# A change to a kernel

A Trainium2 kernel in raw Bass. Each change is traced through the code before it is run; then its result is given, and at the end why.

## The inputs

From the reference program:

~~~python
kernel_name = 'mk_lm_tower_d2_tok_ids1024_r4_724232'
~~~

The reference program's inputs, by name, type and shape:

~~~text
x: int32 [8, 256]
L0_tok_symbol_table: float32 [250, 256]
L0_tok_level_emb: float32 [4, 256]
L0_tok_prec_emb: float32 [7, 256]
L0_tok_scale_weights: float32 [5]
L0_tok_freq_adjust: float32 [128]
L0_tok_comb_weights: float32 [5]
L0_attn_w: float32 [256]
L0_attn_u: float32 [256]
L0_attn_mix_k: float32 [256]
L0_attn_mix_v: float32 [256]
L0_attn_mix_r: float32 [256]
L0_attn_Wk: float32 [256, 256]
L0_attn_Wv: float32 [256, 256]
L0_attn_Wr: float32 [256, 256]
L0_attn_Wo: float32 [256, 256]
L0_ffn_w1: float32 [1024, 256]
L0_ffn_conv_w: float32 [1024, 1, 3]
L0_ffn_conv_b: float32 [1024]
L0_ffn_w2: float32 [256, 1024]
L1_attn_w_attn: float32 [256, 768]
L1_attn_b_attn: float32 [768]
L1_attn_w_proj: float32 [256, 256]
L1_attn_b_proj: float32 [256]
L1_ffn_clip_x: float32 [1]
L1_ffn_clip_down: float32 [1]
L1_ffn_w_gate: float32 [704, 256]
L1_ffn_w_up: float32 [704, 256]
L1_ffn_w_down: float32 [256, 704]
~~~

## The kernel

This version passes the check below. Parts that the changes do not touch are left out, as marked.

~~~python
from contextlib import ExitStack
import numpy as np
import concourse.bass as bass
from concourse import mybir
F32, BF16, I32 = mybir.dt.float32, mybir.dt.bfloat16, mybir.dt.int32
ALU, ACT, AX = mybir.AluOpType, mybir.ActivationFunctionType, mybir.AxisListType
P = 128
B, S, D = 8, 256, 256
TT = S // P
DC = D // P
V = 250
HID, HC = 1024, 8
H, HD = 16, 16
SLOT = 32
QC = H * SLOT // P
FF, FC = 704, 6
CH = 4
NCAND = 8 * CH
ROWS = H * TT
NEWTON = 4
MAGIC = 12582912.0
NEG = -1e30
EPS = 1e-5
ATTN_SCALE = 0.25
TWO_PI_HI, TWO_PI_MID, TWO_PI_LO = 6.28125, 0.0019350051879882812, 3.0199157663e-07
class Chain:
    def __init__(self, eng, sem):
        self.eng, self.sem, self.base, self.n, self.total = eng, sem, 0, 0, 0
    def enter(self, i, per, times):
        self.total += self.n
        self.base = self.total + i * per
        self.n, self.per, self.times = 0, per, times
    def leave(self):
        assert self.n == self.per, (self.n, self.per)
        self.total += self.per * self.times
        self.base, self.n = self.total, 0
    def inc(self, ins):
        ins.then_inc(self.sem, 1)
        self.n += 1
    def sync(self):
        self.eng.wait_ge(self.sem, self.base + self.n)
    def step(self, ins):
        self.inc(ins)
        self.sync()
    def sync_apart(self, scratch):
        self.sync()
        self.inc(self.eng.memset(scratch, 0.0))
DEBUG = None
def tower(nc, d, out):
    ctx = ExitStack()
    with ctx:
        def sb(name, shape, dt=F32):
            return ctx.enter_context(nc.sbuf_tensor(name, shape, dt))
        def sem(name):
            return ctx.enter_context(nc.semaphore(name))
        bank = [ctx.enter_context(nc.psum_tensor(f"bank{i}", [P, 512], F32)) for i in range(8)]
        class Arena:
            def __init__(self, tensor):
                self.tensor, self.at = tensor, 0
            def take(self, shape, dt=F32):
                n = int(np.prod(shape))
                words = n if dt == F32 else n // 2
                ap = self.tensor[:, self.at:self.at + words]
                self.at += words
                assert self.at <= self.tensor.shape[1], self.at
                if dt != F32:
                    ap = ap.bitcast(dt)
                if len(shape) > 1:
                    names = " ".join(f"d{i}" for i in range(len(shape)))
                    ap = ap.rearrange(f"p ({names}) -> p {names}", **{f"d{i}": n for i, n in enumerate(shape)})
                return ap
            def back(self, at=0):
                self.at = at
        ident = sb("ident", [P, P])
        ident16 = sb("ident16", [P, P], BF16)
        mask_qk = sb("mask_qk", [P, 2, P], BF16)
        iota = sb("iota", [P, 8])
        ones = sb("ones", [P, P])
        wait_scratch = sb("wait_scratch", [P, 16])
        neg_half = sb("neg_half", [P, TT])
# ... lines 81 to 95 left out
        h3 = sb("h3", [P, B * TT, D])
        xn4 = sb("xn4", [P, B * TT, D])
        work = sb("work", [P, 19872])
        room = Arena(work)
        stats = sb("stats", [P, TT, 6])
        mv = sb("mv", [P, TT, 2])
        veps = sb("veps", [P, TT])
        rstd = sb("rstd", [P, TT])
        xn = sb("xn", [P, TT, D])
# ... lines 105 to 146 left out
        b_proj = sb("b_proj", [P, D])
# ... lines 148 to 155 left out
        cdiff = room.take([2, ROWS, NCAND])
        csum = room.take([ROWS, 8])
        creset = room.take([ROWS, 8])
        crow = room.take([ROWS, 8])
        tau = room.take([ROWS])
        tstep = room.take([4, ROWS])
        ntau = room.take([QC, TT, 4, SLOT])
        PT = room.take([2, 4, 3 * P])
        yT = room.take([QC, S])
        sums = sb("sums", [P, B])
        amax4 = sb("amax4", [P, B + 4])
        room.back()
        gus = sb("gus", [P, 2, FC])
        guinv = sb("guinv", [P, 2, FC])
        guq = room.take([2, FC, D], BF16)
        gusx = sb("gusx", [P, 2, FC])
        ds = sb("ds", [P, 2, DC])
        wguT = sb("wguT", [P, DC, 2 * FC * P], BF16)
        wdT = sb("wdT", [P, FC, D], BF16)
# ... lines 175 to 177 left out
        glob = sb("glob", [P, 8])
        room.back()
        gated = room.take([FC, B * S])
        TB = 512
# ... lines 182 to 186 left out
        NTB = B * S // TB
# ... lines 188 to 238 left out
        g_var = sem("g_var")
        g_rstd = sem("g_rstd")
        g_xn = sem("g_xn")
        g_xT = sem("g_xT")
        g_xTs = sem("g_xTs")
        g_q = sem("g_q")
        g_k = sem("g_k")
        g_v = sem("g_v")
        g_qs = sem("g_qs")
        g_ks = sem("g_ks")
        g_vs = sem("g_vs")
        g_s = sem("g_s")
        g_z = sem("g_z")
        g_tau = sem("g_tau")
        g_tauT = sem("g_tauT")
        g_qtau = sem("g_qtau")
        g_st = sem("g_st")
        g_p = sem("g_p")
        g_y = sem("g_y")
        g_ys = sem("g_ys")
        g_o = sem("g_o")
        g_h = sem("g_h")
        w_q8 = sem("w_q8")
        w_q8T = sem("w_q8T")
        w_q8s = sem("w_q8s")
        i_col = sem("i_col")
        i_row = sem("i_row")
        i_max = sem("i_max")
        i_all = sem("i_all")
# ... lines 268 to 280 left out
        LD_TOK, LD_W = 16 * 13, 16 * 16
        @block.sync
        def _(sp):
            for dst, src in ((tok8[:], d["x"]),
                             (tok_bc[:], d["x"].rearrange("b s -> (b s)").partition_broadcast(P)),
                             (small[:, 0:5], d["comb"].partition_broadcast(P)),
                             (small[:, 5:10], d["scale"].partition_broadcast(P)),
                             (iota[:], d["iota"]),
                             (sym[:], d["sym"].rearrange("c p n -> p c n")),
                             (lev[:], d["lev"]), (prec[:], d["prec"]), (prec_sel[:], d["prec_sel"]),
                             (freqs[:, 0, :], d["freq"].partition_broadcast(P)),
                             (freqs[:, 1, :], d["math_freq"].partition_broadcast(P)),
                             (pe, d["pe"]), (ident[:], d["ident"])):
                sp.dma_start(dst, src).then_inc(ld_tok, 16)
            for dst, src in ((cols[:], d["cols"]), (wkvr[:], d["wkvr"]), (ident16[:], d["ident16"]),
                             (mask_qk[:], d["mask_qk"]), (w1f[:], d["w1"]), (w2f[:], d["w2"]),
                             (conv[:], d["conv"]), (wguf, d["wgu"]), (wdf[:], d["wd"]),
                             (clips[:], d["clips"].partition_broadcast(P)), (wqkv[:], d["wqkv"]),
                             (bqk[:], d["bqk"]), (v_bias[:], d["v_bias"].partition_broadcast(P)),
                             (wproj[:], d["wproj"]), (b_proj[:], d["b_proj"].partition_broadcast(P)),
                             (inv_k[:], d["inv_k"])):
                sp.dma_start(dst, src).then_inc(ld_w, 16)
            sp.wait_ge(lvl_done, 1)
            for j in range(4):
                sp.dma_start(lv_row[j:j + 1, :], lv8[:, 6, :]).then_inc(lvl_moved, 16)
            out_v = out.rearrange("b (t p) n -> p (b t) n", p=P)
            for tb in range(NTB):
                sp.wait_ge(j_out, tb + 1)
                sp.dma_start(out_v[:, 4 * tb:4 * tb + 4, :], outb[:, tb % 2]).then_inc(stored[tb % 2], 16)
            for half in stored:
                sp.wait_ge(half, 16 * (NTB // 2))
        @block.gpsimd
        def _(pool):
            pool.memset(neg_half[:], -0.5).then_inc(ones_set, 1)
            pool.wait_ge(ones_set, 1)
            with pool.Fori(0, B) as b:
                pool.wait_ge(a_var, b + 1)
                pool.tensor_tensor(rstd[:], veps[:], neg_half[:], ALU.pow).then_inc(a_rstd, 1)
            with pool.Fori(0, B) as b:
                pool.wait_ge(f_var, b + 1)
                pool.tensor_tensor(rstd[:], veps[:], neg_half[:], ALU.pow).then_inc(f_rstd, 1)
            with pool.Fori(0, 2 * B) as b:
                pool.wait_ge(g_var, b + 1)
                pool.tensor_tensor(rstd[:], veps[:], neg_half[:], ALU.pow).then_inc(g_rstd, 1)
        @block.scalar
        def _(act):
            c = Chain(act, act_chain)
            act.wait_ge(sm_in, 1)
            act.activation(small[:, 0:10], small[:, 0:10], ACT.Exp).then_inc(sm_exp, 1)
            act.wait_ge(ld_w, LD_W)
            act.activation(wneg[:], cols[:, 0, :], ACT.Exp).then_inc(wexp, 1)
# ... lines 332 to 349 left out
                for m in range(HC):
                    tap = act.activation(cv[:, m, :], hidT[:, m, 1:S + 1], ACT.Identity,
                                         bias=conv[:, m, 3:4], scale=conv[:, m, 1:2])
                tap.then_inc(f_tap, 1)
                act.wait_ge(f_conv, b + 1)
                act.activation(cv[:], cv[:], ACT.Silu).then_inc(f_silu, 1)
            with act.Fori(0, B) as b:
                act.wait_ge(g_xT, b + 1)
                act.activation(xTg[:], bank[0][:].rearrange("p (c s) -> p c s", c=DC), ACT.Copy)\
                   .then_inc(g_xTs, 1)
                for first, ready, dst, scale, done in ((1, g_q, qT, ATTN_SCALE, g_qs), (3, g_k, kT_s, 1.0, g_ks)):
                    act.wait_ge(ready, b + 1)
                    for m in range(QC):
                        ins = act.activation(dst[:, m, :], bank[first + m // 2][:, (m % 2) * S:(m % 2 + 1) * S],
                                             ACT.Identity, bias=bqk[:, first // 2, m:m + 1], scale=scale)
                    ins.then_inc(done, 1)
                for n in range(H):
                    act.wait_ge(g_s, b * H + (n + 1))
                    act.activation(z[:, n, :], bank[n % 8][:, 0:3 * P], ACT.Copy).then_inc(g_z, 1)
                for n in range(H):
                    act.wait_ge(g_st, b * H + (n + 1))
                    if n >= 8:
                        act.wait_ge(g_y, b * QC + (n // 4 - 1))
                    act.activation(PT[:, (n // 4) % 2, n % 4, :], bank[2 + n % 4][:, 0:3 * P], ACT.Relu)\
                       .then_inc(g_p, 1)
                    if n % 4 == 3:
                        m = n // 4
                        act.wait_ge(g_y, b * QC + (m + 1))
                        act.activation(yT[:, m, :], bank[6 + m % 2][:, 0:S], ACT.Copy).then_inc(g_ys, 1)
            act.activation(clips[:], clips[:], ACT.Exp, scale=-1.0).then_inc(clip_exp, 1)
            with act.Fori(0, NTB) as tb:
                act.wait_ge(i_xT, tb + 1)
                for m in range(DC):
                    ins = act.activation(xq4T[:, m, :], bank[m][:], ACT.Identity, bias=iota[:, 3:4])
                ins.then_inc(i_xTs, 1)
                for m in range(FC):
                    act.wait_ge(i_g, tb * FC + (m + 1))
# ... lines 387 to 391 left out
        def _(pe_):
# ... lines 393 to 433 left out
            pe_.wait_ge(f_sum, 1)
            pe_.matmul(bank[7][:, 0:2], ones[:], wsum[:, 0:2], start=True, stop=True).then_inc(f_mean, 1)
            pe_.wait_ge(w_q8, 1)
            for c in range(DC):
# ... lines 438 to 477 left out
                pe_.wait_ge(f_hq, b + 1)
                for t in range(TT):
                    for m in range(HC):
                        mm = pe_.matmul(bank[1][:, t * D:(t + 1) * D], hq[:, m, t * P:(t + 1) * P],
                                        w2q[:, m, :], start=(m == 0), stop=(m == HC - 1))
                mm.then_inc(f_o, 1)
            with pe_.Fori(0, B) as b:
                pe_.wait_ge(g_xn, b + 1)
                for t in range(TT):
                    for c in range(DC):
                        mm = pe_.transpose(bank[0][:, c * S + t * P:c * S + (t + 1) * P],
                                           xn[:, t, c * P:(c + 1) * P], ident[:])
                mm.then_inc(g_xT, 1)
                pe_.wait_ge(g_xTs, b + 1)
                for first, j, done in ((1, 0, g_q), (3, 1, g_k)):
                    for m in range(QC):
                        for c in range(DC):
                            mm = pe_.matmul(bank[first + m // 2][:, (m % 2) * S:(m % 2 + 1) * S],
                                            wqkv[:, j, c, m * P:(m + 1) * P], xTg[:, c, :],
                                            start=(c == 0), stop=(c == DC - 1))
                    mm.then_inc(done, 1)
                for t in range(TT):
                    for c in range(DC):
                        mm = pe_.matmul(bank[5 + t][:], xTg[:, c, t * P:(t + 1) * P], wqkv[:, 2, c, :],
                                        start=(c == 0), stop=(c == DC - 1))
                mm.then_inc(g_v, 1)
                pe_.wait_ge(g_qs, b + 1)
                pe_.wait_ge(g_ks, b + 1)
                for m in range(QC):
                    if m == 1:
                        pe_.wait_ge(g_vs, b + 1)
                    if m >= 2:
                        pe_.wait_ge(g_z, b * H + 4 * (m - 1))
                    for j in range(4):
                        r, o = slice(SLOT * j, SLOT * j + HD), bank[(4 * m + j) % 8]
                        pe_.matmul(o[:, 0:P], qT[r, m, 0:P], kT_s[r, m, 0:P], start=True, stop=False,
                                   skip_group_check=True)
                        pe_.matmul(o[:, P:3 * P], qT[r, m, P:2 * P], kT_s[r, m, :], start=False, stop=False,
                                   skip_group_check=True)
                    for j in range(4):
                        o = bank[(4 * m + j) % 8]
                        pe_.matmul(o[:, 0:P], ident16[:], mask_qk[:, 0, :], start=False, stop=False,
                                   skip_group_check=True)
                        pe_.matmul(o[:, 2 * P:3 * P], ident16[:], mask_qk[:, 0, :], start=False, stop=True,
                                   skip_group_check=True).then_inc(g_s, 1)
                pe_.wait_ge(g_tau, b + 1)
                for m in range(QC):
                    for t in range(TT):
                        mm = pe_.transpose(bank[m // 2][:, (m % 2) * S + t * P:(m % 2) * S + (t + 1) * P],
                                           ntau[:, m, t].rearrange("p j n -> p (j n)"), ident[:])
                mm.then_inc(g_tauT, 1)
                pe_.wait_ge(g_qtau, b + 1)
                def weights(m):
                    for j in range(4):
                        r, o = slice(SLOT * j, SLOT * j + HD + 1), bank[2 + j]
                        if m >= 1:
                            pe_.wait_ge(g_p, b * H + (4 * (m - 1) + j + 1))
                        pe_.matmul(o[:, 0:2 * P], kT_s[r, m, 0:P], qtau[r, m, :], start=True, stop=False,
                                   skip_group_check=True)
                        pe_.matmul(o[:, 2 * P:3 * P], kT_s[r, m, P:2 * P], qtau[r, m, P:2 * P], start=False,
                                   stop=False, skip_group_check=True)
                    for j in range(4):
                        o = bank[2 + j]
                        pe_.matmul(o[:, 0:P], ident16[:], mask_qk[:, 1, :], start=False, stop=False,
                                   skip_group_check=True)
                        pe_.matmul(o[:, 2 * P:3 * P], ident16[:], mask_qk[:, 1, :], start=False, stop=True,
                                   skip_group_check=True).then_inc(g_st, 1)
                def values(m):
                    if m >= 2:
                        pe_.wait_ge(g_ys, b * QC + (m - 1))
                    for j in range(4):
                        n = 4 * m + j
                        pe_.wait_ge(g_p, b * H + (n + 1))
                        o = bank[6 + m % 2][SLOT * j:SLOT * (j + 1), :]
                        pe_.matmul(o[:, 0:2 * P], vA[:, 0, n * SLOT:(n + 1) * SLOT], PT[:, m % 2, j, 0:2 * P],
                                   start=True, stop=False, skip_group_check=True)
                        mm = pe_.matmul(o[:, P:2 * P], vA[:, 1, n * SLOT:(n + 1) * SLOT],
                                        PT[:, m % 2, j, 2 * P:3 * P], start=False, stop=True,
                                        skip_group_check=True)
                    mm.then_inc(g_y, 1)
                weights(0)
                for m in range(1, QC):
                    weights(m)
                    values(m - 1)
                values(QC - 1)
                pe_.wait_ge(g_ys, b * QC + QC)
                for t in range(TT):
                    for m in range(QC):
                        mm = pe_.matmul(bank[0][:, t * D:(t + 1) * D], yT[:, m, t * P:(t + 1) * P],
                                        wproj[:, m, :], start=(m == 0), stop=(m == QC - 1))
                mm.then_inc(g_o, 1)
            def turn(n):
                pe_.wait_ge(i_col, n)
                pe_.transpose(bank[7][0:1, 0:P], glob[:, 3:4], ident[:]).then_inc(i_row, 1)
                pe_.wait_ge(i_max, n)
                pe_.matmul(bank[7][:, P:P + 1], ones[0:1, :], glob[0:1, 1:2], start=True, stop=True)\
                   .then_inc(i_all, 1)
            turn(1)
            with pe_.Fori(0, NTB) as tb:
                pe_.wait_ge(i_x, tb + 1)
                for t in range(4):
# ... lines 579 to 602 left out
        def _(dve):
            c = Chain(dve, dve_chain)
            step, inc, sync = c.step, c.inc, c.sync
            waited = wait_scratch[:, 0:1]
            inc(dve.memset(ones[:], 1.0))
            inc(dve.memset(xT[:], 0.0))
# ... lines 609 to 622 left out
            step(dve.tensor_tensor_scan(lv8[:, 3, :], lv8[:, 2, :], lv8[:, 1, :], 0.0, ALU.min, ALU.max))
            dve.tensor_tensor(lv8[:, 6, :], lv8[:, 3, :], lv8[:, 1, :], ALU.subtract).then_inc(lvl_done, 1)
            for g in (0, 5):
                step(dve.tensor_reduce(small[:, 10:11], small[:, g:g + 5], AX.X, ALU.max))
# ... lines 627 to 645 left out
            pi32 = float(np.nextafter(np.float32(np.pi), np.float32(0)))
            dve.tensor_scalar(arg, arg, pi32, -pi32, ALU.min, ALU.max).then_inc(arg_ready, 1)
            dve.wait_ge(sm_exp, 1)
            for g in (0, 5):
# ... lines 650 to 674 left out
            dve.wait_ge(lvl_moved, 64)
            dve.tensor_scalar(oh_lv[:], lv_row, iota[0:4, 0:1], None, ALU.is_equal).then_inc(tab_ready, 1)
            dve.wait_ge(wexp, 1)
            step(dve.tensor_scalar(wneg[:], wneg[:], -1.0, None, ALU.mult))
            for m in range(DC):
                step(dve.tensor_scalar(decay[:, m, :], xT[:, m, 1:S + 1], wneg[:, m:m + 1], None, ALU.add))
            PER_A = 25
            with dve.Fori(0, B) as b:
                c.enter(b, PER_A, B)
                tok = tok_bc[:, bass.ds(b * S, S)]
                inc(dve.tensor_scalar(onehot[:, 0, :], tok, iota[:, 0:1], None, ALU.is_equal))
                dve.tensor_scalar(onehot[:, 1, :], tok, iota[:, 1:2], None, ALU.is_equal).then_inc(a_onehot, 1)
                hb = h[:, bass.ds(b * TT, TT), :]
                dve.wait_ge(a_emb, b + 1)
                inc(dve.tensor_tensor(hb, bank[0][:].rearrange("p (t n) -> p t n", t=TT), posn[:], ALU.add))
                c.sync_apart(waited)
                for t in range(TT):
                    inc(dve.bn_stats(stats[:, t, :], h[:, bass.ds(b * TT + t, 1), :]))
                c.sync_apart(waited)
                for t in range(TT):
                    inc(dve.bn_aggr(mv[:, t, :], stats[:, t, :]))
                sync()
                dve.tensor_scalar(veps[:], mv[:, :, 1], EPS, None, ALU.add).then_inc(a_var, 1)
                dve.wait_ge(a_rstd, b + 1)
                for t in range(TT):
# ... lines 700 to 719 left out
                t1.then_inc(a_t[0], 1)
                dve.tensor_tensor(e2[:], kT, o_s[:, :, 1:S + 1], ALU.subtract).then_inc(a_t[1], 1)
                for m in range(DC):
                    inc(dve.scalar_tensor_tensor(no[:, m, :], kT[:, m, :], cols[:, 1, m:m + 1],
                                                 o_s[:, m, 0:S], ALU.add, ALU.max))
                sync()
                dve.tensor_tensor(e3[:], o_s[:, :, 0:S], no[:], ALU.subtract).then_inc(a_t[2], 1)
                for m in range(DC):
                    t4 = dve.scalar_tensor_tensor(e4[:, m, :], kT[:, m, :], cols[:, 1, m:m + 1],
# ... lines 729 to 758 left out
            dve.tensor_reduce(wsum[:, 1:2], w2f[:], AX.XY, ALU.add,
                              apply_absolute_value=True).then_inc(f_sum, 1)
            dve.wait_ge(f_mean, 1)
            step(dve.tensor_scalar(wsum[:, 2:4], bank[7][:, 0:2], 1.0 / (HID * D), 1e-5, ALU.mult, ALU.max))
# ... lines 763 to 779 left out
            for m in range(DC):
                step(dve.tensor_scalar(wdf[:, m, :], wdf[:, m, :], ds[:, 1, m:m + 1], MAGIC, ALU.mult, ALU.add))
            dve.tensor_scalar(wdq, wdf[:], MAGIC, 127.0, ALU.subtract, ALU.min).then_inc(w_q8, 1)
            dve.wait_ge(w_q8T, 1)
            for m in range(DC):
# ... lines 785 to 789 left out
            PER_F = 27
            with dve.Fori(0, B) as b:
                c.enter(b, PER_F, B)
                hb = h[:, bass.ds(b * TT, TT), :]
                for t in range(TT):
                    inc(dve.bn_stats(stats[:, t, :], h[:, bass.ds(b * TT + t, 1), :]))
                c.sync_apart(waited)
                for t in range(TT):
                    inc(dve.bn_aggr(mv[:, t, :], stats[:, t, :]))
                sync()
                dve.tensor_scalar(veps[:], mv[:, :, 1], EPS, None, ALU.add).then_inc(f_var, 1)
                dve.wait_ge(f_rstd, b + 1)
                for t in range(TT):
# ... lines 803 to 814 left out
                sync()
                dve.tensor_scalar(xq[:], xn[:], MAGIC, 127.0, ALU.subtract, ALU.min).then_inc(f_xq, 1)
                dve.wait_ge(f_dqr, b + 1)
                for g in range(4):
# ... lines 819 to 834 left out
                dve.tensor_reduce(cmax[:], cv[:].rearrange("p m s -> p s m"), AX.X, ALU.max,
                                  apply_absolute_value=True).then_inc(f_cmax, 1)
                dve.wait_ge(f_cmaxT, b + 1)
                step(dve.tensor_reduce(amax[:], bank[2][:, 0:S].rearrange("p (t s) -> p t s", t=TT), AX.X,
                                       ALU.max))
                step(dve.tensor_scalar(amax[:], amax[:], 1e-5, 1.0 / 127.0, ALU.max, ALU.mult))
                dve.reciprocal(qscale[:], amax[:]).then_inc(f_s2, 1)
                inc(dve.tensor_scalar(dq[:], amax[:], wsum[:, 3:4], None, ALU.mult))
                dve.wait_ge(f_s2r, b + 1)
                step(dve.tensor_tensor(cv[:], cv[:], bank[3][:, 0:S].unsqueeze(1).broadcast_to([P, HC, S]),
                                       ALU.mult))
                step(dve.tensor_scalar(cv[:], cv[:], MAGIC, None, ALU.add))
                dve.tensor_scalar(hq[:], cv[:], MAGIC, 127.0, ALU.subtract, ALU.min).then_inc(f_hq, 1)
                dve.wait_ge(f_o, b + 1)
                for t in range(TT):
# ... lines 850 to 856 left out
            inc(dve.tensor_copy(crow, inv_k[:, 0:1, :].broadcast_to([P, ROWS, 8])))
            inc(dve.tensor_copy(creset, inv_k[:, 1:2, :].broadcast_to([P, ROWS, 8])))
            ready = dve.memset(amax4[:], 0.0)
            inc(ready)
            sync()
            flat = lambda ap: ap.rearrange("p a b -> p (a b)")
            over = lambda ap: ap.unsqueeze(2).broadcast_to([P, ROWS, NCAND])
            def norm(src, dst, i, n, base):
                for t in range(TT):
                    inc(dve.bn_stats(stats[:, t, :], src[:, bass.ds(i * TT + t, 1), :]))
                c.sync_apart(waited)
                for t in range(TT):
                    inc(dve.bn_aggr(mv[:, t, :], stats[:, t, :]))
                sync()
                dve.tensor_scalar(veps[:], mv[:, :, 1], EPS, None, ALU.add).then_inc(g_var, 1)
                dve.wait_ge(g_rstd, i * 2 + (n + 1))
                for t in range(TT):
                    ins = dve.tensor_scalar(dst(t), src[:, bass.ds(i * TT + t, 1), :], mv[:, t, 0:1],
                                            rstd[:, t:t + 1], ALU.subtract, ALU.mult)
                return ins
            PER_G = 49
            with dve.Fori(0, B) as b:
                c.enter(b, PER_G, B)
                hb = h[:, bass.ds(b * TT, TT), :]
                norm(h, lambda t: xn[:, t, :], b, 0, 0).then_inc(g_xn, 1)
                dve.wait_ge(g_v, b + 1)
                inc(dve.tensor_tensor(hb, hb, b_proj[:].unsqueeze(1).broadcast_to([P, TT, D]), ALU.add))
                for t in range(TT):
                    ins = dve.tensor_tensor(vA[:, t, :], bank[5 + t][:], v_bias[:], ALU.add)
                ins.then_inc(g_vs, 1)
                for n in range(H):
                    if n % 2 == 0:
                        dve.wait_ge(g_z, b * H + (n + 2))
                        dve.memset(wait_scratch[:, n // 2 + 1:n // 2 + 2], 0.0)
                    for t, part in ((0, z[:, n, 0:P]), (1, z[:, n, P:3 * P])):
                        strided = part.rearrange("p (k c) -> p c k", c=CH)
                        for j in range(CH):
                            mx = dve.max(cand[:, 2 * n + t, 8 * j:8 * j + 8], strided[:, j, :])
                inc(mx)
                sync()
# ... lines 897 to 904 left out
                for _ in range(NEWTON):
                    step(dve.tensor_tensor(cdiff[:, 0], cand, over(tau), ALU.subtract))
                    inc(dve.tensor_scalar(cdiff[:, 1], cdiff[:, 0], 0.0, None, ALU.is_gt))
                    step(dve.tensor_scalar(cdiff[:, 0], cdiff[:, 0], 0.0, None, ALU.max))
                    step(dve.tensor_reduce(tstep[:, 0:2, :], cdiff, AX.X, ALU.add))
                    step(dve.reciprocal(tstep[:, 2, :], tstep[:, 1, :]))
                    step(dve.scalar_tensor_tensor(tstep[:, 0, :], tstep[:, 0, :], 1.0, tstep[:, 2, :],
                                                  ALU.subtract, ALU.mult))
                    step(dve.tensor_tensor(tau, tau, tstep[:, 0, :], ALU.add))
                dve.tensor_scalar(ntau[:, :, :, :, HD].rearrange("p m t j -> p m j t"),
                                  tau.rearrange("p (m j t) -> p m j t", m=QC, j=4), -1.0, None,
                                  ALU.mult).then_inc(g_tau, 1)
                dve.wait_ge(g_tauT, b + 1)
                for k in range(2):
                    ins = dve.tensor_tensor(qtau[:, 2 * k:2 * k + 2, :], qT[:, 2 * k:2 * k + 2, :],
                                            bank[k][:].rearrange("p (m s) -> p m s", m=2), ALU.add)
                ins.then_inc(g_qtau, 1)
                dve.wait_ge(g_ys, b * QC + QC)
                dve.tensor_reduce(sums[:, bass.ds(b, 1)], yT, AX.XY, ALU.max)
                dve.wait_ge(g_o, b + 1)
                step(dve.tensor_tensor(h3[:, bass.ds(b * TT, TT), :], hb,
                                       bank[0][:].rearrange("p (t n) -> p t n", t=TT), ALU.add))
                c.sync_apart(waited)
                inc(norm(h3, lambda t: xn4[:, bass.ds(b * TT + t, 1), :], b, 1, 0))
                sync()
                dve.tensor_reduce(amax4[:, bass.ds(b, 1)], xn4[:, bass.ds(b * TT, TT), :], AX.XY, ALU.max,
                                  apply_absolute_value=True).then_inc(g_h, 1)
                c.leave()
            dve.wait_ge(clip_exp, 1)
            dve.wait_ge(g_h, B)
            step(dve.tensor_scalar(clips[:], clips[:], 1.0, None, ALU.add))
            step(dve.reciprocal(clips[:], clips[:]))
            step(dve.tensor_scalar(clips[:], clips[:], 1.0 / 127.0, None, ALU.mult))
            def everywhere(n, src):
                step(dve.tensor_reduce(glob[:, 0:1], src, AX.X, ALU.max))
                dve.tensor_copy(glob[:, 3:4], glob[:, 0:1]).then_inc(i_col, 1)
                dve.wait_ge(i_row, n)
                dve.tensor_reduce(glob[0:1, 1:2], bank[7][0:1, 0:P], AX.X, ALU.max).then_inc(i_max, 1)
                dve.wait_ge(i_all, n)
                step(dve.tensor_copy(glob[:, 2:3], bank[7][:, P:P + 1]))
            everywhere(1, amax4[:, 0:B])
            step(dve.tensor_tensor(glob[:, 4:5], glob[:, 2:3], clips[:, 0:1], ALU.mult))
            step(dve.reciprocal(glob[:, 5:6], glob[:, 4:5]))
            step(dve.tensor_scalar(gusx[:], gus[:], glob[:, 4:5], None, ALU.mult))
            PER_I = 2
            with dve.Fori(0, NTB) as tb:
                c.enter(tb, PER_I, NTB)
                step(dve.tensor_scalar(xr, xn4[:, bass.ds(tb * 4, 4), :], glob[:, 5:6], 127.0, ALU.mult, ALU.min))
                dve.tensor_scalar(xr, xr, -128.0, MAGIC, ALU.max, ALU.add).then_inc(i_x, 1)
                for m in range(FC):
                    dve.wait_ge(i_u, tb * FC + (m + 1))
# ... lines 956 to 967 left out
            step(dve.tensor_scalar(ds_row[:], ds_row[:], glob[:, 6:7], None, ALU.mult))
            def unload(tb):
                dve.wait_ge(j_o, tb + 1)
                if tb >= 2:
                    dve.wait_ge(stored[tb % 2], 16 * (tb // 2))
                ob = outb[:, tb % 2]
                for k in range(2):
                    inc(dve.tensor_tensor(ob[:, 2 * k:2 * k + 2, :],
                                          bank[2 * (tb % 2) + k][:].rearrange("p (t n) -> p t n", t=2),
                                          ds_row[:].unsqueeze(1).broadcast_to([P, 2, D]), ALU.mult))
                sync()
                dve.tensor_tensor(ob, ob, h3[:, 4 * tb:4 * tb + 4, :], ALU.add).then_inc(j_out, 1)
            for tb in range(NTB):
                gt = gated[:, :, tb * TB:(tb + 1) * TB]
                step(dve.tensor_scalar(gt, gt, glob[:, 7:8], 127.0, ALU.mult, ALU.min))
                step(dve.tensor_scalar(gt, gt, -128.0, MAGIC, ALU.max, ALU.add))
                if tb >= 1:
                    dve.wait_ge(j_o, tb)
                dve.tensor_scalar(gq, gt, MAGIC, None, ALU.subtract).then_inc(j_gq, 1)
                if tb >= 1:
                    unload(tb - 1)
            unload(NTB - 1)
def _chunks(a, n=P):
    return np.ascontiguousarray(a.reshape(-1, n, a.shape[-1]).transpose(1, 0, 2))
def _constants():
    import ml_dtypes
    pos = np.arange(S, dtype=np.float32)
# ... lines 995 to 999 left out
    base = (np.float32(1.0) / np.float32(10000.0) ** (np.arange(half, dtype=np.float32) / np.float32(half)))
# ... lines 1001 to 1004 left out
    iota = np.zeros((P, 8), np.float32)
# ... lines 1006 to 1019 left out
    }
def _padded(a, axis, n=SLOT):
    a = np.moveaxis(a, axis, -1)
    out = np.zeros(a.shape[:-1] + (H, n), a.dtype)
    out[..., :HD] = a.reshape(a.shape[:-1] + (H, HD))
    return np.moveaxis(out.reshape(a.shape[:-1] + (H * n,)), -1, axis)
def _layout_late(i):
    w, bias = i["L1_attn_w_attn"], i["L1_attn_b_attn"]
    parts = [_padded(w[:, k * D:(k + 1) * D], 1) for k in range(3)]
# ... lines 1029 to 1040 left out
    }
def _layout(i):
    sym = np.zeros((2, P, D), np.float32)
    sym.reshape(2 * P, D)[:V] = i["L0_tok_symbol_table"]
# ... lines 1045 to 1055 left out
def kernel(**inputs):
# ... lines 1057 to 1061 left out
    for name, a in {**_layout(host), **_constants()}.items():
        a = np.ascontiguousarray(a)
        arrays[f"in_{name}"] = a
        d[name] = nc.dram_tensor(f"in_{name}", a.shape, mybir.dt.from_np(a.dtype), kind="ExternalInput").ap()
    out = nc.dram_tensor("out_0", (B, S, D), F32, kind="ExternalOutput").ap()
# ... lines 1067 to 1070 left out
~~~

## The check

Each version is built for the chip and then run in the instruction-level simulator with its race detector on. The run must end, and the outputs must be finite and agree with the reference within bounds. A version can fail by a data race, a semaphore race, a deadlock, NaN or inf, wrong values, a read of memory that it has not written, or a refusal by the build. The simulator fills memory that was never written with NaN and refuses most reads of bytes that still belong to an earlier tile. The race detector takes semaphore waits and drains, with what follows from them, as order. Queue order serves between TensorE's matmuls and transposes, except in the row-tile case below; on another engine it does not order a compute instruction's write after an earlier compute instruction's read, whatever the distance. It also counts as data races, when nothing orders them, two engines on one PSUM bank and 32-partition quadrant, reads included; two matmuls from different row tiles of one tiling mode into one bank and quadrant; and two Pool instructions in which different Q7 cores both read or both write the same 16 partitions, the cores being counted from each operand's start partition. A wait on an engine's compute instruction covers its earlier compute instructions. Most reads of SBUF or PSUM bytes last written under another tensor's name are refused, padding included.

## Change 1, to the kernel above

~~~diff
--- before.py
+++ after.py
@@ -17,6 +17,8 @@
 CH = 4
 NCAND = 8 * CH
 ROWS = H * TT
+FULL_NEWTON = 20
+SUM_TOL = 2.0 ** -15
 NEWTON = 4
 MAGIC = 12582912.0
 NEG = -1e30
@@ -162,6 +164,7 @@
         ntau = room.take([QC, TT, 4, SLOT])
         PT = room.take([2, 4, 3 * P])
         yT = room.take([QC, S])
+        flag = sb("flag", [1, 1], I32)
         sums = sb("sums", [P, B])
         amax4 = sb("amax4", [P, B + 4])
         room.back()
@@ -258,6 +261,9 @@
         g_ys = sem("g_ys")
         g_o = sem("g_o")
         g_h = sem("g_h")
+        g_flag = sem("g_flag")
+        newton_chain = sem("newton_chain")
+        again_chain = sem("again_chain")
         w_q8 = sem("w_q8")
         w_q8T = sem("w_q8T")
         w_q8s = sem("w_q8s")
@@ -319,9 +325,15 @@
             with pool.Fori(0, B) as b:
                 pool.wait_ge(f_var, b + 1)
                 pool.tensor_tensor(rstd[:], veps[:], neg_half[:], ALU.pow).then_inc(f_rstd, 1)
-            with pool.Fori(0, 2 * B) as b:
-                pool.wait_ge(g_var, b + 1)
+            with pool.Fori(0, 2 * B) as n:
+                pool.wait_ge(g_var, n + 1)
                 pool.tensor_tensor(rstd[:], veps[:], neg_half[:], ALU.pow).then_inc(g_rstd, 1)
+            pool.wait_ge(g_flag, 1)
+            redo = pool.value_load(flag[0:1, 0:1], min_val=0, max_val=1)
+            with pool.If(redo > 0):
+                with pool.Fori(0, 2 * B) as n:
+                    pool.wait_ge(g_var, n + (2 * B + 1))
+                    pool.tensor_tensor(rstd[:], veps[:], neg_half[:], ALU.pow).then_inc(g_rstd, 1)
         @block.scalar
         def _(act):
             c = Chain(act, act_chain)
@@ -353,29 +365,36 @@
                 tap.then_inc(f_tap, 1)
                 act.wait_ge(f_conv, b + 1)
                 act.activation(cv[:], cv[:], ACT.Silu).then_inc(f_silu, 1)
-            with act.Fori(0, B) as b:
-                act.wait_ge(g_xT, b + 1)
+            def attention(b, i, general):
+                act.wait_ge(g_xT, i + 1)
                 act.activation(xTg[:], bank[0][:].rearrange("p (c s) -> p c s", c=DC), ACT.Copy)\
                    .then_inc(g_xTs, 1)
                 for first, ready, dst, scale, done in ((1, g_q, qT, ATTN_SCALE, g_qs), (3, g_k, kT_s, 1.0, g_ks)):
-                    act.wait_ge(ready, b + 1)
+                    act.wait_ge(ready, i + 1)
                     for m in range(QC):
                         ins = act.activation(dst[:, m, :], bank[first + m // 2][:, (m % 2) * S:(m % 2 + 1) * S],
                                              ACT.Identity, bias=bqk[:, first // 2, m:m + 1], scale=scale)
                     ins.then_inc(done, 1)
                 for n in range(H):
-                    act.wait_ge(g_s, b * H + (n + 1))
+                    act.wait_ge(g_s, i * H + (n + 1))
                     act.activation(z[:, n, :], bank[n % 8][:, 0:3 * P], ACT.Copy).then_inc(g_z, 1)
                 for n in range(H):
-                    act.wait_ge(g_st, b * H + (n + 1))
+                    act.wait_ge(g_st, i * H + (n + 1))
                     if n >= 8:
-                        act.wait_ge(g_y, b * QC + (n // 4 - 1))
+                        act.wait_ge(g_y, i * QC + (n // 4 - 1))
                     act.activation(PT[:, (n // 4) % 2, n % 4, :], bank[2 + n % 4][:, 0:3 * P], ACT.Relu)\
                        .then_inc(g_p, 1)
                     if n % 4 == 3:
                         m = n // 4
-                        act.wait_ge(g_y, b * QC + (m + 1))
+                        act.wait_ge(g_y, i * QC + (m + 1))
                         act.activation(yT[:, m, :], bank[6 + m % 2][:, 0:S], ACT.Copy).then_inc(g_ys, 1)
+            with act.Fori(0, B) as b:
+                attention(b, b, False)
+            act.wait_ge(g_flag, 1)
+            redo = act.value_load(flag[0:1, 0:1], min_val=0, max_val=1)
+            with act.If(redo > 0):
+                with act.Fori(0, B) as b:
+                    attention(b, b + B, True)
             act.activation(clips[:], clips[:], ACT.Exp, scale=-1.0).then_inc(clip_exp, 1)
             with act.Fori(0, NTB) as tb:
                 act.wait_ge(i_xT, tb + 1)
@@ -481,14 +500,14 @@
                         mm = pe_.matmul(bank[1][:, t * D:(t + 1) * D], hq[:, m, t * P:(t + 1) * P],
                                         w2q[:, m, :], start=(m == 0), stop=(m == HC - 1))
                 mm.then_inc(f_o, 1)
-            with pe_.Fori(0, B) as b:
-                pe_.wait_ge(g_xn, b + 1)
+            def attention(b, i, general):
+                pe_.wait_ge(g_xn, i + 1)
                 for t in range(TT):
                     for c in range(DC):
                         mm = pe_.transpose(bank[0][:, c * S + t * P:c * S + (t + 1) * P],
                                            xn[:, t, c * P:(c + 1) * P], ident[:])
                 mm.then_inc(g_xT, 1)
-                pe_.wait_ge(g_xTs, b + 1)
+                pe_.wait_ge(g_xTs, i + 1)
                 for first, j, done in ((1, 0, g_q), (3, 1, g_k)):
                     for m in range(QC):
                         for c in range(DC):
@@ -501,13 +520,13 @@
                         mm = pe_.matmul(bank[5 + t][:], xTg[:, c, t * P:(t + 1) * P], wqkv[:, 2, c, :],
                                         start=(c == 0), stop=(c == DC - 1))
                 mm.then_inc(g_v, 1)
-                pe_.wait_ge(g_qs, b + 1)
-                pe_.wait_ge(g_ks, b + 1)
+                pe_.wait_ge(g_qs, i + 1)
+                pe_.wait_ge(g_ks, i + 1)
                 for m in range(QC):
                     if m == 1:
-                        pe_.wait_ge(g_vs, b + 1)
+                        pe_.wait_ge(g_vs, i + 1)
                     if m >= 2:
-                        pe_.wait_ge(g_z, b * H + 4 * (m - 1))
+                        pe_.wait_ge(g_z, i * H + 4 * (m - 1))
                     for j in range(4):
                         r, o = slice(SLOT * j, SLOT * j + HD), bank[(4 * m + j) % 8]
                         pe_.matmul(o[:, 0:P], qT[r, m, 0:P], kT_s[r, m, 0:P], start=True, stop=False,
@@ -520,18 +539,18 @@
                                    skip_group_check=True)
                         pe_.matmul(o[:, 2 * P:3 * P], ident16[:], mask_qk[:, 0, :], start=False, stop=True,
                                    skip_group_check=True).then_inc(g_s, 1)
-                pe_.wait_ge(g_tau, b + 1)
+                pe_.wait_ge(g_tau, i + 1)
                 for m in range(QC):
                     for t in range(TT):
                         mm = pe_.transpose(bank[m // 2][:, (m % 2) * S + t * P:(m % 2) * S + (t + 1) * P],
                                            ntau[:, m, t].rearrange("p j n -> p (j n)"), ident[:])
                 mm.then_inc(g_tauT, 1)
-                pe_.wait_ge(g_qtau, b + 1)
+                pe_.wait_ge(g_qtau, i + 1)
                 def weights(m):
                     for j in range(4):
                         r, o = slice(SLOT * j, SLOT * j + HD + 1), bank[2 + j]
                         if m >= 1:
-                            pe_.wait_ge(g_p, b * H + (4 * (m - 1) + j + 1))
+                            pe_.wait_ge(g_p, i * H + (4 * (m - 1) + j + 1))
                         pe_.matmul(o[:, 0:2 * P], kT_s[r, m, 0:P], qtau[r, m, :], start=True, stop=False,
                                    skip_group_check=True)
                         pe_.matmul(o[:, 2 * P:3 * P], kT_s[r, m, P:2 * P], qtau[r, m, P:2 * P], start=False,
@@ -544,10 +563,10 @@
                                    skip_group_check=True).then_inc(g_st, 1)
                 def values(m):
                     if m >= 2:
-                        pe_.wait_ge(g_ys, b * QC + (m - 1))
+                        pe_.wait_ge(g_ys, i * QC + (m - 1))
                     for j in range(4):
                         n = 4 * m + j
-                        pe_.wait_ge(g_p, b * H + (n + 1))
+                        pe_.wait_ge(g_p, i * H + (n + 1))
                         o = bank[6 + m % 2][SLOT * j:SLOT * (j + 1), :]
                         pe_.matmul(o[:, 0:2 * P], vA[:, 0, n * SLOT:(n + 1) * SLOT], PT[:, m % 2, j, 0:2 * P],
                                    start=True, stop=False, skip_group_check=True)
@@ -560,14 +579,23 @@
                     weights(m)
                     values(m - 1)
                 values(QC - 1)
-                pe_.wait_ge(g_ys, b * QC + QC)
+                pe_.wait_ge(g_ys, i * QC + QC)
                 for t in range(TT):
                     for m in range(QC):
                         mm = pe_.matmul(bank[0][:, t * D:(t + 1) * D], yT[:, m, t * P:(t + 1) * P],
                                         wproj[:, m, :], start=(m == 0), stop=(m == QC - 1))
                 mm.then_inc(g_o, 1)
+            with pe_.Fori(0, B) as b:
+                attention(b, b, False)
+            pe_.wait_ge(i_col, 1)
+            pe_.transpose(bank[7][0:1, 0:P], glob[:, 3:4], ident[:]).then_inc(i_row, 1)
+            pe_.wait_ge(g_flag, 1)
+            redo = pe_.value_load(flag[0:1, 0:1], min_val=0, max_val=1)
+            with pe_.If(redo > 0):
+                with pe_.Fori(0, B) as b:
+                    attention(b, b + B, True)
             def turn(n):
-                pe_.wait_ge(i_col, n)
+                pe_.wait_ge(i_col, n + 1)
                 pe_.transpose(bank[7][0:1, 0:P], glob[:, 3:4], ident[:]).then_inc(i_row, 1)
                 pe_.wait_ge(i_max, n)
                 pe_.matmul(bank[7][:, P:P + 1], ones[0:1, :], glob[0:1, 1:2], start=True, stop=True)\
@@ -861,9 +889,10 @@
             sync()
             flat = lambda ap: ap.rearrange("p a b -> p (a b)")
             over = lambda ap: ap.unsqueeze(2).broadcast_to([P, ROWS, NCAND])
-            def norm(src, dst, i, n, base):
-                for t in range(TT):
-                    inc(dve.bn_stats(stats[:, t, :], src[:, bass.ds(i * TT + t, 1), :]))
+            def norm(c, src, dst, b, i, n):
+                inc, sync = c.inc, c.sync
+                for t in range(TT):
+                    inc(dve.bn_stats(stats[:, t, :], src[:, bass.ds(b * TT + t, 1), :]))
                 c.sync_apart(waited)
                 for t in range(TT):
                     inc(dve.bn_aggr(mv[:, t, :], stats[:, t, :]))
@@ -871,22 +900,42 @@
                 dve.tensor_scalar(veps[:], mv[:, :, 1], EPS, None, ALU.add).then_inc(g_var, 1)
                 dve.wait_ge(g_rstd, i * 2 + (n + 1))
                 for t in range(TT):
-                    ins = dve.tensor_scalar(dst(t), src[:, bass.ds(i * TT + t, 1), :], mv[:, t, 0:1],
+                    ins = dve.tensor_scalar(dst(t), src[:, bass.ds(b * TT + t, 1), :], mv[:, t, 0:1],
                                             rstd[:, t:t + 1], ALU.subtract, ALU.mult)
                 return ins
             PER_G = 49
-            with dve.Fori(0, B) as b:
-                c.enter(b, PER_G, B)
+            newton = Chain(dve, newton_chain)
+            def full_rows(b):
+                with dve.Fori(0, FULL_NEWTON) as k:
+                    with dve.Fori(0, H) as n:
+                        newton.enter((b * FULL_NEWTON + k) * H + n, 13, B * FULL_NEWTON * H)
+                        for t, lo, hi in ((0, 0, P), (1, P, 3 * P)):
+                            zt = z[:, bass.ds(n, 1), lo:hi].rearrange("p a s -> p (a s)")
+                            above, over_it = (flat(cdiff[:, v])[:, 0:hi - lo] for v in range(2))
+                            tr = tau[:, bass.ds(2 * n + t, 1)]
+                            newton.inc(dve.tensor_scalar(above, zt, tr, tr, ALU.max, ALU.subtract))
+                            newton.step(dve.tensor_scalar(over_it, zt, tr, None, ALU.is_gt))
+                            dve.tensor_reduce(tstep[:, 0, t:t + 1], above, AX.X, ALU.add)
+                            newton.step(dve.tensor_reduce(tstep[:, 1, t:t + 1], over_it, AX.X, ALU.add))
+                            newton.step(dve.reciprocal(tstep[:, 2, t:t + 1], tstep[:, 1, t:t + 1]))
+                            newton.step(dve.scalar_tensor_tensor(tstep[:, 0, t:t + 1], tstep[:, 0, t:t + 1], 1.0,
+                                                                 tstep[:, 2, t:t + 1], ALU.subtract, ALU.mult))
+                            newton.step(dve.tensor_tensor(tr, tr, tstep[:, 0, t:t + 1], ALU.add))
+                        newton.inc(dve.memset(waited, 0.0))
+                        newton.leave()
+            def attention(c, b, i, general):
+                step, inc, sync = c.step, c.inc, c.sync
+                c.enter(b, PER_G + (1 if general else 0), B)
                 hb = h[:, bass.ds(b * TT, TT), :]
-                norm(h, lambda t: xn[:, t, :], b, 0, 0).then_inc(g_xn, 1)
-                dve.wait_ge(g_v, b + 1)
-                inc(dve.tensor_tensor(hb, hb, b_proj[:].unsqueeze(1).broadcast_to([P, TT, D]), ALU.add))
+                norm(c, h, lambda t: xn[:, t, :], b, i, 0).then_inc(g_xn, 1)
+                dve.wait_ge(g_v, i + 1)
+                inc(dve.tensor_tensor(xn[:], hb, b_proj[:].unsqueeze(1).broadcast_to([P, TT, D]), ALU.add))
                 for t in range(TT):
                     ins = dve.tensor_tensor(vA[:, t, :], bank[5 + t][:], v_bias[:], ALU.add)
                 ins.then_inc(g_vs, 1)
                 for n in range(H):
                     if n % 2 == 0:
-                        dve.wait_ge(g_z, b * H + (n + 2))
+                        dve.wait_ge(g_z, i * H + (n + 2))
                         dve.memset(wait_scratch[:, n // 2 + 1:n // 2 + 2], 0.0)
                     for t, part in ((0, z[:, n, 0:P]), (1, z[:, n, P:3 * P])):
                         strided = part.rearrange("p (k c) -> p c k", c=CH)
@@ -911,25 +960,42 @@
                     step(dve.scalar_tensor_tensor(tstep[:, 0, :], tstep[:, 0, :], 1.0, tstep[:, 2, :],
                                                   ALU.subtract, ALU.mult))
                     step(dve.tensor_tensor(tau, tau, tstep[:, 0, :], ALU.add))
+                if general:
+                    c.sync_apart(waited)
+                    full_rows(b)
                 dve.tensor_scalar(ntau[:, :, :, :, HD].rearrange("p m t j -> p m j t"),
                                   tau.rearrange("p (m j t) -> p m j t", m=QC, j=4), -1.0, None,
                                   ALU.mult).then_inc(g_tau, 1)
-                dve.wait_ge(g_tauT, b + 1)
+                dve.wait_ge(g_tauT, i + 1)
                 for k in range(2):
                     ins = dve.tensor_tensor(qtau[:, 2 * k:2 * k + 2, :], qT[:, 2 * k:2 * k + 2, :],
                                             bank[k][:].rearrange("p (m s) -> p m s", m=2), ALU.add)
                 ins.then_inc(g_qtau, 1)
-                dve.wait_ge(g_ys, b * QC + QC)
+                dve.wait_ge(g_ys, i * QC + QC)
                 dve.tensor_reduce(sums[:, bass.ds(b, 1)], yT, AX.XY, ALU.max)
-                dve.wait_ge(g_o, b + 1)
-                step(dve.tensor_tensor(h3[:, bass.ds(b * TT, TT), :], hb,
+                dve.wait_ge(g_o, i + 1)
+                step(dve.tensor_tensor(h3[:, bass.ds(b * TT, TT), :], xn[:],
                                        bank[0][:].rearrange("p (t n) -> p t n", t=TT), ALU.add))
                 c.sync_apart(waited)
-                inc(norm(h3, lambda t: xn4[:, bass.ds(b * TT + t, 1), :], b, 1, 0))
+                inc(norm(c, h3, lambda t: xn4[:, bass.ds(b * TT + t, 1), :], b, i, 1))
                 sync()
                 dve.tensor_reduce(amax4[:, bass.ds(b, 1)], xn4[:, bass.ds(b * TT, TT), :], AX.XY, ALU.max,
                                   apply_absolute_value=True).then_inc(g_h, 1)
                 c.leave()
+            with dve.Fori(0, B) as b:
+                attention(c, b, b, False)
+            sync()
+            step(dve.tensor_reduce(glob[:, 0:1], sums[:], AX.X, ALU.max))
+            dve.tensor_tensor(glob[:, 3:4], glob[:, 0:1], iota[:, 2:3], ALU.mult).then_inc(i_col, 1)
+            dve.wait_ge(i_row, 1)
+            step(dve.tensor_reduce(glob[0:1, 1:2], bank[7][0:1, 0:P], AX.X, ALU.max))
+            dve.tensor_scalar(flag[:], glob[0:1, 1:2], 1.0 + SUM_TOL, None, ALU.is_gt).then_inc(g_flag, 1)
+            dve.wait_ge(g_flag, 1)
+            redo = dve.value_load(flag[0:1, 0:1], min_val=0, max_val=1)
+            again = Chain(dve, again_chain)
+            with dve.If(redo > 0):
+                with dve.Fori(0, B) as b:
+                    attention(again, b, b + B, True)
             dve.wait_ge(clip_exp, 1)
             dve.wait_ge(g_h, B)
             step(dve.tensor_scalar(clips[:], clips[:], 1.0, None, ALU.add))
@@ -938,7 +1004,7 @@
             def everywhere(n, src):
                 step(dve.tensor_reduce(glob[:, 0:1], src, AX.X, ALU.max))
                 dve.tensor_copy(glob[:, 3:4], glob[:, 0:1]).then_inc(i_col, 1)
-                dve.wait_ge(i_row, n)
+                dve.wait_ge(i_row, n + 1)
                 dve.tensor_reduce(glob[0:1, 1:2], bank[7][0:1, 0:P], AX.X, ALU.max).then_inc(i_max, 1)
                 dve.wait_ge(i_all, n)
                 step(dve.tensor_copy(glob[:, 2:3], bank[7][:, P:P + 1]))
~~~

### Trace

1. Hunks in order.
 - Constants: `FULL_NEWTON = 20`, `SUM_TOL = 2.0 ** -15`.
 - `flag`, a [1, 1] I32 SBUF tensor.
 - Three semaphores: `g_flag`, `newton_chain`, `again_chain`.
 - Pool: the loop variable is renamed; a wait on `g_flag`, a load of `flag`, and an `If` holding a second `g_var`/`g_rstd` loop offset by 2B are added.
 - ACT: the loop body becomes `attention(b, i, general)`, waits count by `i`; then flag, `If`, and a second pass with i = b + B.
 - PE: the same, plus a transpose of `glob[:, 3:4]` into `bank[7]` with `i_col`/`i_row`; `turn` waits `i_col >= n + 1`.
 - DVE: `norm` takes a chain and separate b and i; `full_rows` is new; `h + b_proj` goes into `xn` instead of `h`; `sums` is reduced into `glob`, then `flag`; `If` with a second pass.
 - `everywhere` waits `i_row >= n + 1`.

2. New tensor and semaphores. `flag` is 4 bytes before padding and the semaphores are three; a space sum is not needed. Writer of `flag`: `dve.tensor_scalar(flag[:], ...)` with `g_flag`. Each of Pool, ACT, PE and DVE executes `wait_ge(g_flag, 1)` before its `value_load`. It is written once only, so no later write can meet those reads.

3. Does `xn` now carry two lives safely? `norm` writes `xn` and increments `g_xn`; PE transposes `xn` and increments `g_xT`, later `g_v`. DVE executes `dve.wait_ge(g_v, i + 1)` before `tensor_tensor(xn[:], hb, ...)`. PE's `g_v` increment follows the transposes, and PE began them after `g_xn`, so both the earlier write by DVE and the reads by PE are ordered. For b = 0 the values are g_xn 1, g_xT 1, g_v 1; for b = 3 all are 4; for b = 7 all are 8.

4. Is the sum in `xn` complete when h3 is formed? The add is counted by `inc`, and many `step` calls (four Newton rounds) lie between it and `step(dve.tensor_tensor(h3[...], xn[:], ...))`. That read is itself waited for, so `norm` of trip b + 1 may overwrite `xn`. The second norm of the same trip writes `xn4`, not `xn`. The value is h + b_proj + bank 0, the same as before; `h` stays unmodified, which the second pass needs. Printed later code takes the residual from `h3`.

5. Chain counts. The moved add still makes one increment, and `norm` receives the same chain, so `PER_G = 49` holds for the first pass. The second pass adds `c.sync_apart(waited)`, one `inc`, and enters with 50. `full_rows`: per t one `inc` and five `step` calls (is_gt, the second reduce, reciprocal, scalar_tensor_tensor, add), so six; two t give 12, and the memset makes 13. That agrees with 13 in `newton.enter`. Its index at b = 0, k = 0, n = 0 is 0 (base 0); at n = 1 it is 1 (base 13); at b = 7, k = 19, n = 15 it is (159)*16 + 15 = 2559, base 33267. The final count is 33280. The Trainium skill does not say what largest value a semaphore holds.

6. Counts of the loops under `If`. First pass ends with g_xT 8, g_s 128, g_ys 32, g_var 16. Second pass at i = 8: ACT waits g_s 129, PE waits g_xn 9, DVE waits `g_rstd` 8*2 + 1 = 17. Pool waits `n + 17`, so 17 at n = 0 and 32 at n = 15; DVE's last `g_var` is the 32nd. All agree.

7. The tail after the first pass. `sync()` waits for the chain total, which includes the h3 step of b = 7; that step stands after the uncounted `tensor_reduce(sums[...])`, and a wait on an engine's compute instruction covers its earlier compute instructions. All eight columns of `sums` are therefore written. `glob[:, 0:1]` is written under `step`, then multiplied by `iota[:, 2:3]` into `glob[:, 3:4]`, `i_col` 1. `iota` was loaded whole by DMA. What column 2 contains is left out (`_constants`).

8. Does the new transpose collide in bank 7? Before it PE passed `wait_ge(g_ys, i * QC + QC)`, at i = 7 g_ys >= 32, so ACT's copies from banks 6 and 7 have ended. ACT then stands at `g_flag` and touches no bank. PE writes `bank[7][0:1, 0:P]`, `i_row` 1; DVE waits for it and reads under `step`, then writes `flag`. PE moves on only at `g_flag` 1, which follows that read. Bank 7 has one user at a time.

9. Reuse of `glob`. `everywhere(1)` writes `glob[:, 0:1]`: its earlier reader, the multiply, precedes the step after `i_row`. It writes `glob[:, 3:4]`: PE's read ended before `i_row` 1. It writes `glob[0:1, 1:2]`: the flag comparison is closed by `dve.wait_ge(g_flag, 1)`. `turn(1)` now waits `i_col >= 2` and raises `i_row` to 2, and `everywhere(1)` waits 2. `i_max` and `i_all` get nothing from the new exchange, so their thresholds n stay right. A later call with n = 2, if the omitted lines hold one, shifts to 3 on both sides.

10. Can a wait be met by foreign increments? `i_col` and `g_flag` come from DVE alone and `i_row` from PE alone. The second `i_col` follows DVE's wait on `i_row` 1, hence PE's wait on `i_col` 1. If the branch runs, `dve.wait_ge(g_h, B)` is already met by the first pass; the read of `amax4` then rests on the `step` calls on `clips`, each on a DVE instruction after the last reduce, so order remains.

11. Is there a wait cycle? `flag` needs PE's first transpose, which needs only `i_col`. Pool, ACT and PE reach `g_flag` after their first passes, and none of those waits on the flag. All four engines read the same value, so they take the same branch.

12. The branch itself, should it run. `z` for t = 0 uses 0:128 and for t = 1 128:384, as in the `dve.max` lines; `tau` index 2n + t matches `cand`. `cdiff[:, v]` flattened has 32*32 = 1024 elements, and at most 256 are used. `max` then `subtract` gives relu(z - tau), and the update is the Newton step used above. The uncounted reduce is followed by a stepped one, so its `above` read ends before the next write. `tstep` and `tau` writes are each stepped before their readers. The `ntau` read follows the last step. Recomputing from unmodified `h` gives equal or better converged rows, so the result is right if the flag is set; if it is not, the result rests on the first pass and on what the flag tests.

13. Hazards of the new pointers: `tr` is passed twice as a [P, 1] pointer scalar of one dtype, which the Trainium skill's page on DVE scalar operands requires. DVE reads one PSUM operand at most in the new lines. The `flag` write is to SBUF in I32, holding 0 or 1.

14. Weighing. No fault is found on either branch. The riskiest new access is the reuse of `xn` for h + b_proj beside PE's transposes, closed by `dve.wait_ge(g_v, i + 1)`; next is bank 7 in the flag exchange, closed by `g_ys` and `g_flag`. What remains is the builder's handling of nested loops in an `If`. The forecast is a pass.

Verdict before the run: it passes the check (chance of passing: 85 in 100).

### Result

The version passed the check.

## Why change 1 passed

A near version deadlocked:

~~~text
DeadlockException: Deadlock detected!
simulate(): machine quiescent with 22 timeline(s) still parked — deadlock:
  core 0 I-1328: parked on SemWait { wait: SyncWait { sync_type: semaphore, id: 188, ant_name: Some("i_col"), wait_mode: sem_ge_imm, wait_value: Some(2), wait_reg: None }, receive_overhead_ns: 29 }
  core 0 I-2858: parked on SemWait { wait: SyncWait { sync_type: semaphore, id: 102, ant_name: Some("dve_chain"), wait_mode: sem_ge_imm, wait_value: Some(1322), wait_reg: None }, receive_overhead_ns: 7 }
[cut]
~~~

From that version to this one:

~~~diff
--- before.py
+++ after.py
@@ -264,4 +264,5 @@
         g_flag = sem("g_flag")
         newton_chain = sem("newton_chain")
+        again_chain = sem("again_chain")
         w_q8 = sem("w_q8")
         w_q8T = sem("w_q8T")
@@ -889,5 +890,6 @@
             flat = lambda ap: ap.rearrange("p a b -> p (a b)")
             over = lambda ap: ap.unsqueeze(2).broadcast_to([P, ROWS, NCAND])
-            def norm(src, dst, b, i, n):
+            def norm(c, src, dst, b, i, n):
+                inc, sync = c.inc, c.sync
                 for t in range(TT):
                     inc(dve.bn_stats(stats[:, t, :], src[:, bass.ds(b * TT + t, 1), :]))
@@ -922,8 +924,9 @@
                         newton.inc(dve.memset(waited, 0.0))
                         newton.leave()
-            def attention(b, i, general):
+            def attention(c, b, i, general):
+                step, inc, sync = c.step, c.inc, c.sync
                 c.enter(b, PER_G + (1 if general else 0), B)
                 hb = h[:, bass.ds(b * TT, TT), :]
-                norm(h, lambda t: xn[:, t, :], b, i, 0).then_inc(g_xn, 1)
+                norm(c, h, lambda t: xn[:, t, :], b, i, 0).then_inc(g_xn, 1)
                 dve.wait_ge(g_v, i + 1)
                 inc(dve.tensor_tensor(xn[:], hb, b_proj[:].unsqueeze(1).broadcast_to([P, TT, D]), ALU.add))
@@ -975,5 +978,5 @@
                                        bank[0][:].rearrange("p (t n) -> p t n", t=TT), ALU.add))
                 c.sync_apart(waited)
-                inc(norm(h3, lambda t: xn4[:, bass.ds(b * TT + t, 1), :], b, i, 1))
+                inc(norm(c, h3, lambda t: xn4[:, bass.ds(b * TT + t, 1), :], b, i, 1))
                 sync()
                 dve.tensor_reduce(amax4[:, bass.ds(b, 1)], xn4[:, bass.ds(b * TT, TT), :], AX.XY, ALU.max,
@@ -981,5 +984,5 @@
                 c.leave()
             with dve.Fori(0, B) as b:
-                attention(b, b, False)
+                attention(c, b, b, False)
             sync()
             step(dve.tensor_reduce(glob[:, 0:1], sums[:], AX.X, ALU.max))
@@ -990,7 +993,8 @@
             dve.wait_ge(g_flag, 1)
             redo = dve.value_load(flag[0:1, 0:1], min_val=0, max_val=1)
+            again = Chain(dve, again_chain)
             with dve.If(redo > 0):
                 with dve.Fori(0, B) as b:
-                    attention(b, b + B, True)
+                    attention(again, b, b + B, True)
             dve.wait_ge(clip_exp, 1)
             dve.wait_ge(g_h, B)
~~~

The easiest place to break is the DVE chain across an `If` that may be skipped. `Chain` counts while the code is traced, but the semaphore rises only when instructions execute. `c.enter` and `c.leave` in the second pass add 50 × 8 = 400 to a chain's Python total whether or not the branch runs.

The passing version gives that pass its own counter: `again = Chain(dve, again_chain)` and `attention(again, b, b + B, True)`. `norm` and `attention` rebind `inc` and `sync` from the chain they receive, so no increment in the branch goes to `dve_chain`. No line after the branch waits on `again_chain`. `newton_chain` is likewise waited on only inside `full_rows`.

The near version called `attention(b, b + B, True)` on `c`. With the branch skipped, every later `step` waits for 400 increments that never occur. The message fits: a wait on `dve_chain` for 1322 is parked, and another is parked on `i_col` for 2. Likely these are the first `step` on `clips` and PE's `turn(1)`, whose second `i_col` comes only from `everywhere(1, ...)` behind that step. The message names no source lines. The rule comes from the `Chain` code; the message confirms the stall.

On a chip. No chip run of this version is shown, and a pass in the simulator leaves that open.

The trace in hindsight. The forecast was right, but no step reached the point that decides the case. Step 5 counted 49, 50 and 13 correctly, and step 11 showed that all engines take the same branch. Neither asked what the later `dve_chain` thresholds become when that branch is skipped, and `again_chain` appears only in the list of hunks. Steps 7 and 12 lean on left-out lines: column 2 of `iota` decides what the flag tests. The pass settles step 14's doubt that the builder accepts the nested loops in an `If`. The near version's stall indicates that the branch was skipped there, so the rerun's values and its 33280 increments of `newton_chain` are probably not run.

To carry over. When a counted chain of waits is extended into a runtime branch, check the thresholds after the branch for the case that it is skipped; the counts traced inside it must not enter a threshold that later code waits for, unless the skipped path makes the same increments.
